# A change to a kernel

A Trainium2 kernel in raw Bass. Each change is traced through the code before it is run; then its result is given, and at the end why.

## The inputs

From the reference program:

~~~python
kernel_name = 'mk_hybrid_d1_jaxref_r8_30f164'
~~~

The reference program's inputs, by name, type and shape:

~~~text
L0_attn_a_x: float32 [8, 256, 128]
L0_attn_a_Qw: float32 [128, 128]
L0_attn_a_Kw: float32 [128, 128]
L0_attn_a_Vw: float32 [128, 128]
L0_attn_b_W_DQ: float32 [64, 8]
L0_attn_b_W_UQ: float32 [8, 64]
L0_attn_b_W_DKV: float32 [128, 8]
L0_attn_b_W_UKV: float32 [16, 128]
L0_attn_b_W_QR: float32 [64, 8]
L0_attn_b_W_KR: float32 [64, 8]
L0_attn_b_W_O: float32 [8, 8]
L0_attn_b_q_norm_w: float32 [8]
L0_attn_b_k_norm_w: float32 [8]
L0_ffn_ln1_g: float32 [128]
L0_ffn_ln1_b: float32 [128]
L0_ffn_ln2_g: float32 [128]
L0_ffn_ln2_b: float32 [128]
L0_ffn_wq: float32 [128, 128]
L0_ffn_bq: float32 [128]
L0_ffn_wk: float32 [128, 128]
L0_ffn_bk: float32 [128]
L0_ffn_wv: float32 [128, 128]
L0_ffn_bv: float32 [128]
L0_ffn_wo: float32 [128, 128]
L0_ffn_bo: float32 [128]
L0_ffn_gate_w: float32 [128, 8]
L0_ffn_gate_b: float32 [8]
L0_ffn_w1: float32 [8, 128, 512]
L0_ffn_b1: float32 [8, 512]
L0_ffn_w2: float32 [8, 512, 128]
L0_ffn_b2: float32 [8, 128]
~~~

## The kernel

This version passes the check below. Parts that the changes do not touch are left out, as marked.

~~~python
from contextlib import ExitStack
import concourse.bass as bass
from concourse import mybir
F32 = mybir.dt.float32
BF16 = mybir.dt.bfloat16
I32 = mybir.dt.int32
ALU = mybir.AluOpType
ACT = mybir.ActivationFunctionType
AX_X = mybir.AxisListType.X
P = 128
B, S = 8, 256
T = B * S
NT = T // P
CH = 512
NC = T // CH
H, DH = 16, 8
E, F = 8, 512
# ... lines 18 to 24 stand in the diff
SLOTS = 3
AHEAD = 8
SLOT = H * S
LN_EPS = 1e-5
RMS_EPS = 1.1920929e-07
NEG = -1e30
ONES16 = 0x3F803F80
HEAD_SCALE = DH ** -0.5
PB = P * S
QPARTS = 5
GC = 8 * DH + 8
def at_least(eng, sem, count):
    if isinstance(count, int) and count <= 0:
        return
    eng.wait_ge(sem, count)
def hybrid_block_kernel(nc, a, out):
    ctx = ExitStack()
    with ctx:
        ctx.enter_context(nc.allow_non_contiguous_dma("small weights are laid out on load"))
        def sb(name, shape, dt=F32):
            return ctx.enter_context(nc.sbuf_tensor(name, shape, dt))
        def sems(prefix, names):
            each = {n: ctx.enter_context(nc.semaphore(prefix + "_" + n)) for n in names.split()}
            return each
        q_parts = nc.dram_tensor("q_parts", (B, QPARTS, P * S), BF16, kind="Internal")
        k_parts = nc.dram_tensor("k_parts", (B, 3, P * S), BF16, kind="Internal")
        hat_rows = [nc.dram_tensor(f"hat_rows{i}", (T, 2 * P), F32, kind="Internal") for i in range(2)]
        moe_out = nc.dram_tensor("moe_out", (T, P), F32, kind="Internal")
        X = sb("X", [P, T])
        HAT = sb("HAT", [P, T])
        UV = sb("UV", [P, 2 * T])
        U, V = UV[:, 0:T], UV[:, T:2 * T]
        XT = sb("XT", [P, T])
        QP = sb("QP", [P, 3 * T], BF16)
        KP = sb("KP", [P, 3 * T], BF16)
        QS = sb("QS", [P, SLOTS * SLOT], BF16)
        KS = sb("KS", [P, SLOTS * SLOT], BF16)
        VP = sb("VP", [P, 2 * H * 32])
        PR = sb("PR", [P, 8 * CH])
        OT = sb("OT", [P, S])
        OTOK = sb("OTOK", [P, S])
        RC = sb("RC", [P, S])
        RES, RES2 = (sb(n, [P, 2 * CH]) for n in ("RES", "RES2"))
        MN = sb("MN", [P, 2 * 2 * 8])
        MHL = sb("MHL", [P, 2 * 2 * 16], BF16)
        MT = sb("MT", [16, 2 * S], BF16)
        W1 = sb("W1", [P, E * F])
        W2 = sb("W2", [P, E * F])
        B1C = sb("B1C", [P, E * FC])
        B2R = sb("B2R", [P, E * P])
        wa = {n: sb("a_" + n, [P, P]) for n in ("Qw", "Kw", "Vw")}
        WN = RES[:, 0:2 * P]
        WQ, WK, WV, WO = (sb(n, [P, P]) for n in ("WQ", "WK", "WV", "WO"))
        GW = sb("GW", [P, E])
        GBR = sb("GBR", [P, E])
        BVR = sb("BVR", [P, P])
        BOR = sb("BOR", [P, P])
        COLS = sb("COLS", [P, 8])
        BQ, BK, G1, BE1, G2, BE2, QNW, KNW = (COLS[:, i:i + 1] for i in range(8))
        EPS = sb("EPS", [P, 3])
        TABLE = sb("TABLE", [P, 2])
        BDQK = sb("BDQK", [P, 2 * P])
        BDQ, BDK = BDQK[:, 0:P], BDQK[:, P:2 * P]
        BDG, BDV, BDO = (sb(n, [P, P]) for n in ("BDG", "BDV", "BDO"))
        SMALL = sb("SMALL", [P, 64])
        IDF = sb("IDF", [P, P])
        IDB = sb("IDB", [P, P], BF16)
        MSK = sb("MSK", [P, 2 * P], BF16)
        TRI = sb("TRI", [P, P], BF16)
        ONB = sb("ONB", [P, P], BF16)
        SELT = sb("SELT", [P, GC])
        BLK = sb("BLK", [P, P])
        BLKP = sb("BLKP", [P, P])
        BLKO = sb("BLKO", [P, P])
        REV = sb("REV", [P, E1])
        UPTO = sb("UPTO", [P, E * E])
        J128 = sb("J128", [P, NT])
        I24 = sb("I24", [P, NR])
        IOTA = sb("IOTA", [P, P])
        COL = sb("COL", [P, 1])
        ST = sb("ST", [P, NT * 6])
        tok = {n: sb("t_" + n, [P, NT]) for n in ("a", "b", "mean", "var", "std", "rstd", "c", "rt", "nm", "rs")}
        R = {n: RES[:, i * P:(i + 1) * P] for i, n in enumerate(("lg", "eq", "hw", "slot"))}
# ... lines 108 to 114 left out
        CMP = RC[:, 0:NR * (E - 1)]
        CMPU = RES[:, 4 * P:4 * P + NR * (E - 1)]
        EXF, TAF = (sb(n, [P, NR]) for n in ("EXF", "TAF"))
        EXI = sb("EXI", [P, NR], I32)
        TAU = sb("TAU", [P, NR], I32)
# ... lines 120 to 123 left out
        OWN = sb("OWN", [P, NR])
# ... lines 125 to 133 left out
        XST, YS, W1S, MIDT = ([PR[:, o + i * w:o + (i + 1) * w] for i in range(n)]
                              for o, w, n in ((0, P, 2), (2 * P, P, NY), ((NY + 2) * P, F, 2), ((NY + 10) * P, F, 2)))
        XROW = [UV[:, 2 * i * P:(2 * i + 2) * P] for i in range(NT)]
        XS, YROW = ([x[:, h * P:(h + 1) * P] for x in XROW] for h in range(2))
# ... lines 138 to 140 left out
        PAIR1 = KP[:, NT * 2 * NT:NT * 2 * NT + NT * NR]
        B1R = RES2[0:E * FC, 0:P]
        HITF = KP[:, NT * 2 * NT + NT * NR:NT * 3 * NT + NT * NR].rearrange("p (t i) -> p t i", i=NT)
# ... lines 144 to 173 left out
        def phase_end(eng, own, k):
            eng.drain().then_inc(own, 1)
            for other in (ph["pe"], ph["act"], ph["dve"], ph["pool"], ph["sp"]):
                if other is not own:
# ... lines 178 to 260 left out
        def transpose_act(act, s, gain=None, bias=None, chunks=range(NC)):
            for c in chunks:
                act.wait_ge(s["xt_ps"], c + 1)
                dst = XT[:, c * CH:(c + 1) * CH]
                if gain is None:
# ... lines 266 to 415 left out
        def next_pe(pe, s, core, b, n):
            if n == 4:
                c = next_chunk(b, 5)
                if c is not None:
# ... lines 420 to 424 left out
                if c is not None:
# ... lines 426 to 430 left out
            if n == 12:
                c = next_chunk(b, 4)
                if c is not None:
# ... lines 434 to 439 left out
                if c is not None:
# ... lines 441 to 443 left out
        def next_out(pe, s, b, u):
            if u == 0:
                c = next_chunk(b, 5)
                if c is not None:
                    pe.wait_ge(s["r2"], 2 * c + 1)
                c = next_chunk(b, 6)
                if c is not None:
                    pe.wait_ge(s["v_ev"], c + 1)
            else:
                c = next_chunk(b, 4)
                if c is not None:
                    pe.wait_ge(s["xt"], c + 1)
                c = next_chunk(b, 5)
                if c is not None:
# ... lines 458 to 460 left out
        def next_act(act, s, b, n):
# ... lines 462 to 468 left out
            if n == 6:
                c = next_chunk(b, 4)
                if c is not None:
# ... lines 472 to 480 left out
                if c is not None:
# ... lines 482 to 488 left out
                if c is not None:
                    act.wait_ge(s["v_ps"], c + 1)
                    act.activation(V[:, c * CH:(c + 1) * CH], bank[5][:, :], ACT.Copy).then_inc(s["v_ev"], 1)
            if n == 10:
                c = next_chunk(b, 5)
                if c is not None:
                    second(c, 0)
            if n == 14:
                c = next_chunk(b, 4)
                if c is not None:
# ... lines 499 to 502 left out
                if c is not None:
                    first_part(c, 1)
            if n == 2:
                c = next_chunk(b, 6)
                if c is not None:
                    second(c, 1)
        def next_dve(dve, s, core, b, n):
# ... lines 510 to 521 left out
            if c is not None:
# ... lines 523 to 561 left out
            if c is not None:
# ... lines 563 to 566 left out
        def next_pool(pool, s, b, r):
# ... lines 568 to 574 left out
            if c is not None and r == 2:
                third(c, 0)
            c = next_chunk(b, 6)
            if c is not None:
# ... lines 579 to 584 left out
            if c is not None:
# ... lines 586 to 594 left out
        def core_pe(pe, s, merged):
# ... lines 596 to 600 left out
            def scores(b, n):
# ... lines 602 to 611 left out
                for qt in range(2):
                    last = pe.matmul(dst[:, qt * S:(qt + 1) * S], QS[0:SHIFT, bass.ds(slot_of(b) + n * S + qt * P, P)],
                                     KS[0:SHIFT, bass.ds(slot_of(b) + n * S, S)], start=True, stop=True)
                last.then_inc(s["scored"], 1)
            def causal_scores(b, g, j):
# ... lines 617 to 621 left out
                for i in range(n):
                    o = slot_of(b) + (first + i) * S
                    pe.matmul(bank[m % 2][:, i * w:(i + 1) * w], QS[0:SHIFT, bass.ds(o + qt * P, P)],
                              KS[0:SHIFT, bass.ds(o, w)], start=i == 0, stop=False)
# ... lines 626 to 628 left out
            def shifted(b, n):
# ... lines 630 to 635 left out
                for kt in range(2):
                    lo = P if causal(b) and kt else 0
                    d = dst[:, kt * S:kt * S + S - lo]
                    last = pe.matmul(d, KS[:, bass.ds(slot_of(b) + n * S + kt * P, P)],
                                     QS[:, bass.ds(slot_of(b) + n * S + lo, S - lo)],
# ... lines 641 to 925 left out
        def core_sp(sp, s, parts, merged):
            batches = 2 * B if merged else B
            def store_next(c):
# ... lines 929 to 932 left out
                sp.dma_start(bass.AP(k_parts, 6 * c * PB, [[S, P], [PB, 6], [1, S]]),
                             KP[:, 6 * c * S:6 * (c + 1) * S].rearrange("p (x s) -> p x s", s=S)).then_inc(stored, 16)
                for b in (2 * c, 2 * c + 1):
                    for first, n in ((0, 3), (3, 2)):
                        sp.dma_start(bass.AP(q_parts, (QPARTS * b + first) * PB, [[S, P], [PB, n], [1, S]]),
                                     QP[:, 3 * b * S:(3 * b + n) * S].rearrange("p (i s) -> p i s", s=S))\
                            .then_inc(stored, 16)
            def store_parts(c):
                sp.wait_ge(s_pre["q_done"], 2 * (c + 1))
                sp.dma_start(bass.AP(k_parts, 6 * c * PB, [[S, P], [PB, 6], [1, S]]),
                             KP[:, 6 * c * S:6 * (c + 1) * S].rearrange("p (x s) -> p x s", s=S)).then_inc(parts[c], 16)
                for b in (2 * c, 2 * c + 1):
                    for first, n in ((0, 3), (3, 2)):
                        sp.dma_start(bass.AP(q_parts, (QPARTS * b + first) * PB, [[S, P], [PB, n], [1, S]]),
                                     QP[:, 3 * b * S:(3 * b + n) * S].rearrange("p (i s) -> p i s", s=S))\
                            .then_inc(parts[c], 16)
            def store_batch(b, stored):
                sp.dma_start(bass.AP(k_parts, 3 * b * PB, [[S, P], [PB, 3], [1, S]]),
                             KP[:, 3 * b * S:3 * (b + 1) * S].rearrange("p (x s) -> p x s", s=S)).then_inc(stored, 16)
                for first, n in ((0, 3), (3, 2)):
                    sp.dma_start(bass.AP(q_parts, (QPARTS * b + first) * PB, [[S, P], [PB, n], [1, S]]),
# ... lines 954 to 967 left out
            def rows_in(b, lo, hi, sem):
                o = slot_of(b)
                for i in range(3):
                    rows = slice(3 * DH * i, 3 * DH * (i + 1))
                    sp.dma_start(QS[rows, o + lo:o + hi],
                                 bass.AP(q_parts, (QPARTS * (b % B) + i) * PB + lo, [[SLOT, 3 * DH], [1, hi - lo]])).then_inc(sem, 16)
                    sp.dma_start(KS[rows, o + lo:o + hi],
                                 bass.AP(k_parts, 3 * (b % B) * PB + lo, [[SLOT, 3 * DH], [1, hi - lo]])).then_inc(sem, 16)
# ... lines 976 to 986 left out
            for b in range(SLOTS, batches):
                load(b)
                if merged:
                    c = next_chunk(b, B - 1)
                    if c is not None:
# ... lines 992 to 1081 left out
        def expert_reg(eng, i):
            return eng.value_load(EXI[0:1, i:i + 1], min_val=0, max_val=E - 1)
        def ffn_post_pe(pe, s, turn, first_layer):
# ... lines 1085 to 1113 left out
            def pair_sums():
                pe.wait_ge(s["pair1"], 1)
                for t in range(NT):
                    last = pe.matmul(bank[5][:, 0:NR], SLOT1[:, t * P:(t + 1) * P],
                                     PAIR1[:, t * NR:(t + 1) * NR], start=(t == 0), stop=(t == NT - 1))
# ... lines 1119 to 1123 left out
            for k in range(NR + 2):
# ... lines 1125 to 1130 left out
                if 0 <= i < NR:
# ... lines 1132 to 1141 left out
                if 0 <= i < NR:
# ... lines 1143 to 1145 left out
                    for c in range(FC):
                        last = pe.matmul(bank[6 + i % 2][:, 0:P], MIDT[i % 2][:, c * P:(c + 1) * P],
                                         W2[:, bass.ds(e * F + c * P, P)], start=(c == 0), stop=(c == FC - 1))
                    last.then_inc(s["down"], 1)
            pe.wait_ge(s["out"], NR)
            if first_layer:
                pe.wait_ge(s["back0"], 16)
        def ffn_post_act(act, s):
# ... lines 1154 to 1157 left out
            for k in range(NR + 1):
# ... lines 1159 to 1163 left out
                if i < NR:
                    tau = act.value_load(TAU[0:1, i:i + 1], min_val=0, max_val=NT - 1)
                    act.wait_ge(s["x_tb"], min(i, NT - 1) + 1)
                    at_least(act, s["up"], i - 1)
                    act.activation(XST[i % 2], XALL[:, bass.ds(tau * P, P)], ACT.Copy).then_inc(s["x_k"], 1)
# ... lines 1169 to 1172 left out
        def ffn_post_dve(dve, s, turn, first_layer):
# ... lines 1174 to 1180 left out
            def over_t(row):
                return row.rearrange("p (o e) -> p o e", o=1).to_broadcast([P, NT, E])
# ... lines 1183 to 1185 left out
            hot = te(HOTB[:, :])
            dve_then(dve, dve.tensor_tensor(lg, te(bank[4][:, 0:P]), over_t(GBR[:, :]), ALU.add))
            dve_then(dve, dve.tensor_reduce(out=TOP[:, :], in_=lg, axis=AX_X, op=ALU.max))
            dve_then(dve, dve.tensor_tensor(eq, lg, over_e(TOP[:, :]), ALU.is_equal))
            dve_then(dve, dve.tensor_tensor(eq, eq, over_t(REV[:, 0:E]), ALU.mult))
            dve_then(dve, dve.tensor_reduce(out=TOP[:, :], in_=eq, axis=AX_X, op=ALU.max))
            dve.tensor_tensor(hot, over_e(TOP[:, :]), over_t(REV[:, 0:E]), ALU.is_equal).then_inc(s["hot"], 1)
            dve_then(dve, dve.tensor_tensor(G9[:, :].rearrange("p (t e) -> p t e", e=E1),
                                            TOP[:, :].rearrange("p (t o) -> p t o", o=1).to_broadcast([P, NT, E1]),
                                            REV[:, :].rearrange("p (o e) -> p o e", o=1).to_broadcast([P, NT, E1]),
                                            ALU.is_gt))
            with nc.allow_low_precision(reason="counts of at most 16 tiles"):
                below = dve.tensor_reduce(out=CNT9[:, :], in_=G9[:, :].rearrange("p (t e) -> p e t", e=E1), axis=AX_X,
                                          op=ALU.add)
            below.then_inc(s["below"], 1)
            dve.wait_ge(s["prefix"], 1)
            dve_then(dve, dve.tensor_tensor(sl, te(bank[5][:, 0:P]), hot, ALU.mult))
            dve.tensor_copy(SLSE[:, NT:], bank[5][:, P:P + E1])
            dve_then(dve, dve.tensor_reduce(out=SLSE[:, 0:NT], in_=sl, axis=AX_X, op=ALU.add))
            dve_then(dve, dve.tensor_copy(SLOTI[:, :], SLSE[:, :]))
            dve_then(dve, dve.tensor_scalar(HII[:, :], SLOTI[:, :], 7, None, ALU.arith_shift_right))
            dve_then(dve, dve.tensor_copy(HIF[:, :], HII[:, :]))
            dve_then(dve, dve.scalar_tensor_tensor(out=LOF[:, :], in0=HIF[:, :], scalar=-float(P), in1=SLSE[:, :],
                                                   op0=ALU.mult, op1=ALU.add))
            first, within = HIF[:, NT:NT + E], LOF[:, NT:NT + E]
            hit = TILE1.rearrange("p (t k i) -> p t k i", k=2, i=NT)
            dve.tensor_scalar(RT_["u"][:, :], within, 0.0, None, ALU.is_gt)
            dve_then(dve, dve.tensor_tensor(HITF, HIF[:, 0:NT].rearrange("p (t o) -> p t o", o=1).to_broadcast([P, NT, NT]),
                                            I24[:, 0:NT].rearrange("p (o i) -> p o i", o=1).to_broadcast([P, NT, NT]),
                                            ALU.is_equal))
            dve.tensor_scalar(hit[:, :, 0, :], HITF, COL[:, :], None, ALU.mult)
            dve.tensor_tensor(hit[:, :, 1, :], HITF,
                              J128[:, :].rearrange("p (t o) -> p t o", o=1).to_broadcast([P, NT, NT]),
                              ALU.mult).then_inc(s["tile1"], 1)
            for c in range(NC):
                dve.tensor_tensor(SLOT1[:, c * CH:(c + 1) * CH].rearrange("p (t s) -> p t s", s=P),
                                  LOF[:, 4 * c:4 * c + 4].rearrange("p (t o) -> p t o", o=1).to_broadcast([P, 4, P]),
                                  IOTA[:, :].rearrange("p (o s) -> p o s", o=1).to_broadcast([P, 4, P]),
                                  ALU.is_equal).then_inc(s["slot1"], 1)
            upto = lambda x: x.rearrange("p (e j) -> p e j", j=E)
            dve_then(dve, dve.tensor_tensor(upto(RC[:, 0:E * E]), upto(UPTO[:, :]),
                                            RT_["u"][:, :].rearrange("p (o j) -> p o j", o=1).to_broadcast([P, E, E]),
                                            ALU.mult))
            dve_then(dve, dve.tensor_reduce(out=RT_["w"][:, :], in_=upto(RC[:, 0:E * E]), axis=AX_X, op=ALU.add))
            dve.wait_ge(s["sums"], 1)
            dve.tensor_copy(GIDS[:, :], bank[4][:, 0:NT]).then_inc(s["gids"], 1)
            def by_pair(x):
                return x.rearrange("p (k j) -> p k j", j=E - 1)
            def over_k(row):
                return row.rearrange("p (o j) -> p o j", o=1).to_broadcast([P, NR, E - 1])
            dve_then(dve, dve.tensor_tensor(RT_["c"][:, :], first, RT_["w"][:, :], ALU.add))
            dve_then(dve, dve.tensor_tensor(by_pair(CMP), over_k(RT_["c"][:, 1:E]),
                                            I24[:, :].rearrange("p (k o) -> p k o", o=1).to_broadcast([P, NR, E - 1]),
                                            ALU.is_le))
            dve.tensor_tensor(by_pair(CMPU), by_pair(CMP), over_k(RT_["u"][:, 1:E]), ALU.mult)
            dve_then(dve, dve.tensor_reduce(out=EXF[:, :], in_=by_pair(CMP), axis=AX_X, op=ALU.add))
            dve.tensor_copy(EXI[:, :], EXF[:, :]).then_inc(s["experts"], 1)
            dve_then(dve, dve.tensor_reduce(out=TAF[:, :], in_=by_pair(CMPU), axis=AX_X, op=ALU.add))
            dve_then(dve, dve.tensor_tensor(TAF[:, :], I24[:, :], TAF[:, :], ALU.subtract))
            dve.tensor_scalar(TAU[:, :], TAF[:, :], float(NT - 1), None, ALU.min).then_inc(s["taus"], 1)
            dve.wait_ge(s["experts"], 1)
            if first_layer:
                dve.wait_ge(ld["moe"], 48)
            expert = [expert_reg(dve, i) for i in range(2)]
            def first_weights(i):
                at_least(dve, s["up"], i - 1)
                dve.tensor_copy(W1S[i % 2], W1[:, bass.ds(expert[i] * F, F)]).then_inc(s["w1"], 1)
            first_weights(0)
            first_weights(1)
            dve_then(dve, dve.tensor_tensor(hw, hot, over_t(RT_["w"][:, :]), ALU.mult))
            dve_then(dve, dve.tensor_reduce(out=KAP[:, :], in_=hw, axis=AX_X, op=ALU.add))
            dve_then(dve, dve.tensor_tensor(KAP[:, :], KAP[:, :], HIF[:, 0:NT], ALU.add))
            dve.tensor_tensor(PAIR1.rearrange("p (t i) -> p t i", i=NR),
                              KAP[:, :].rearrange("p (t o) -> p t o", o=1).to_broadcast([P, NT, NR]),
                              I24[:, :].rearrange("p (o i) -> p o i", o=1).to_broadcast([P, NT, NR]),
                              ALU.is_equal).then_inc(s["pair1"], 1)
            def own_rows():
                dve.wait_ge(s["pair_sums"], 1)
                dve_then(dve, dve.tensor_copy(OWN[:, :], bank[5][:, 0:NR]))
            def evict(i):
# ... lines 1266 to 1276 stand in the diff
                i = k - 1
                if i < NR:
                    dve.wait_ge(s["up"], i + 1)
                    at_least(dve, s["down"], i - 1)
                    bias = B1C[:, bass.ds(expert[i] * FC, FC)].rearrange("p (c o) -> p c o", o=1)
                    dve.tensor_tensor(MIDT[i % 2].rearrange("p (c t) -> p c t", t=P),
                                      bank[2 + i % 2][:, :].rearrange("p (c t) -> p c t", t=P),
                                      bias.to_broadcast([P, FC, P]), ALU.add).then_inc(s["mid"], 1)
                i = k + 1
                if i < NR:
                    expert.append(expert_reg(dve, i))
# ... lines 1288 to 1298 stand in the diff
            for i in range(NT):
                at_least(pool, s["x_t"], i - AHEAD + 1)
                pool.indirect_dma_start(XROW[i], None, bass.AP(hr, 0, [[2 * P, T], [1, 2 * P]]),
                                        bass.IndirectOffsetOnAxis(GIDS[:, i:i + 1], 0)).then_inc(rows[f"in{i}"], 16)
            for i in range(NT):
                pool.wait_ge(s["y"], i + E)
                pool.indirect_dma_start(bass.AP(dst, 0, [[P, T], [1, P]]),
                                        bass.IndirectOffsetOnAxis(GIDS[:, i:i + 1], 0), YROW[i], None)\
                    .then_inc(rows["out"], 16)
        def ffn_post_sp(sp, s, turn, hr, last_layer):
            def store(src, half, c):
                sp.dma_start(bass.AP(hr, 2 * c * CH * P + half * P, [[2 * P, P], [2 * P * P, CH // P], [1, P]]),
                             src[:, c * CH:(c + 1) * CH].rearrange("p (t c) -> p t c", c=P)).then_inc(rows["stored"], 16)
            sp.wait_ge(s["xu"], EARLY // 4)
            for c in range(EARLY // 4):
                store(X, 1, c)
            for c in range(NC):
                sp.wait_ge(s["v_hat"], 4 * c + 4)
                store(HAT, 0, c)
            sp.wait_ge(s["xu"], NC)
            store(X, 1, NC - 1)
            sp.wait_ge(rows["stored"], 32 * NC * (turn + 1))
            sp.wait_ge(rows["out"], 16 * NT * (turn + 1))
            if not last_layer:
                for c in range(NC):
                    sp.dma_start(X[:, c * CH:(c + 1) * CH].rearrange("p (t c) -> p t c", c=P),
                                 bass.AP(moe_out, c * CH * P, [[P, P], [P * P, CH // P], [1, P]])).then_inc(s[f"back{c}"], 16)
        def b_small_pe(pe):
            pe.wait_ge(prep["repeated"], 1)
            pe.matmul(bank[7][:, 0:P], TWS[0:64, 0:P], TWS[0:64, P:2 * P], start=True, stop=True)
            pe.matmul(bank[7][:, P:2 * P], TWS[:, 2 * P:3 * P], TWS[:, 3 * P:4 * P], start=True, stop=True)
            pe.matmul(bank[7][:, 2 * P:3 * P], TWS[0:64, 4 * P:5 * P], TWS[0:64, 5 * P:6 * P], start=True, stop=True)
            pe.matmul(bank[7][:, 3 * P:4 * P], TWS[:, 2 * P:3 * P], TWS[:, 6 * P:7 * P], start=True, stop=True)\
                .then_inc(prep["product"], 1)
        GROUPS = NT // 2
        QKB, VB, TB = (7, 0, 3), (1, 2), (4, 3, 2, 4)
        def b_pre_pe(pe, s):
            def x_turned(c):
                pe.wait_ge(s["hat"], 4 * c + 4)
                if c == NC - 1:
                    pe.wait_ge(s["r2"], 1)
                for i in range(4):
                    last = pe.transpose(bank[TB[c]][:, i * P:(i + 1) * P], hat_(4 * c + i), IDF[:, :])
                last.then_inc(s["xt_ps"], 1)
            def queries_keys(g):
                c = g // 2
                pe.wait_ge(s["xt"], c + 1)
                at_least(pe, s["scaled"], g - 2)
                for i in range(2):
                    last = pe.matmul(bank[QKB[g % 3]][:, i * S:(i + 1) * S], tile_(XT, 2 * g + i), BDQK[:, :],
                                     start=True, stop=True)
                last.then_inc(s["qk_ps"], 1)
            def products(g):
                queries_keys(g)
                half_values(g)
            def half_values(g):
                c = g // 2
                if g % 2 == 0:
                    at_least(pe, s["v_ev"], c - 1)
                if g == 2:
                    pe.wait_ge(s["xt"], 3)
                for i in range(2):
                    o = (2 * (g % 2) + i) * P
                    last = pe.matmul(bank[VB[c % 2]][:, o:o + P], tile_(XT, 2 * g + i), BDV[:, :],
                                     start=True, stop=True)
                if g % 2:
                    last.then_inc(s["v_ps"], 1)
            warm(pe, WARM)
            x_turned(0)
            products(0)
            products(1)
            x_turned(1)
            queries_keys(2)
            b_pre_turn(pe, s, 0)
            x_turned(2)
            b_pre_turn(pe, s, 1)
            half_values(2)
            products(3)
            products(4)
            x_turned(3)
# ... lines 1379 to 1562 left out
        def _(sp):
            for sem, t, n in ((ld["x"], 0, 4), (ld["x_rest"], 4, NT - 4)):
                sp.dma_start(tile_(X, t, n).rearrange("p (t c) -> p t c", c=P),
                             bass.AP(a["x"].tensor, t * P * P, [[P, P], [P * P, n], [1, P]])).then_inc(sem, 16)
            for n in ("Qw", "Kw", "Vw"):
                sp.dma_start(wa[n][:, :], a[n]).then_inc(ld["wa"], 16)
            def column(dst, name, dims, first=0):
                sp.dma_start(dst, bass.AP(a[name].tensor, first, dims)).then_inc(ld["small"], 16)
            def repeated(dst, name, n, sem):
                sp.dma_start(dst, bass.AP(a[name].tensor, 0, [[0, P], [1, n]])).then_inc(sem, 16)
            for dst, name in ((WN[:, 0:P], "wq"), (WN[:, P:2 * P], "wk"), (WV[:, :], "wv")):
                sp.dma_start(dst, a[name]).then_inc(ld["ffn"], 16)
            sp.dma_start(B1R, bass.AP(a["b1"].tensor, 0, [[P, E * FC], [1, P]])).then_inc(ld["b1"], 16)
            for g in range(2):
                sp.dma_start(WO[64 * g:64 * g + 64, :],
                             bass.AP(a["wo"].tensor, 16 * g * P, [[32 * P, 4], [P, 16], [1, P]])).then_inc(ld["ffn"], 16)
# ... lines 1579 to 1597 left out
            sp.dma_start(W1[:, :].rearrange("p (e f) -> p e f", f=F),
                         bass.AP(a["w1"].tensor, 0, [[F, P], [P * F, E], [1, F]])).then_inc(ld["moe"], 16)
            sp.dma_start(W2[:, :].rearrange("p (g n) -> p g n", n=P),
                         bass.AP(a["w2"].tensor, 0, [[P, P], [P * P, E * FC], [1, P]])).then_inc(ld["moe"], 16)
# ... lines 1602 to 1619 left out
        def _(pool):
# ... lines 1621 to 1653 left out
            done(pool.iota(I24[:, :], [[1, NR]], base=0, channel_multiplier=0, allow_small_or_imprecise_dtypes=True))
# ... lines 1655 to 1767 left out
~~~

## The check

Each version is built for the chip and then run in the instruction-level simulator with its race detector on. The run must end, and the outputs must be finite and agree with the reference within bounds. A version can fail by a data race, a semaphore race, a deadlock, NaN or inf, wrong values, a read of memory that it has not written, or a refusal by the build. The simulator fills memory that was never written with NaN and refuses most reads of bytes that still belong to an earlier tile. The race detector takes semaphore waits and drains, with what follows from them, as order. Queue order serves between TensorE's matmuls and transposes, except in the row-tile case below; on another engine it does not order a compute instruction's write after an earlier compute instruction's read, whatever the distance. It also counts as data races, when nothing orders them, two engines on one PSUM bank and 32-partition quadrant, reads included; two matmuls from different row tiles of one tiling mode into one bank and quadrant; and two Pool instructions in which different Q7 cores both read or both write the same 16 partitions, the cores being counted from each operand's start partition. A wait on an engine's compute instruction covers its earlier compute instructions. Most reads of SBUF or PSUM bytes last written under another tensor's name are refused, padding included.

## Change 1, to the kernel above

~~~diff
--- before.py
+++ after.py
@@ -18,7 +18,7 @@
 FC = F // P
 NR = NT + E - 1
 SHIFT = P - 2
-NY = 2
+NY = 3
 E1 = E + 1
 WARM = 16
 DENSE = 12
@@ -1266,11 +1266,12 @@
                 dve.wait_ge(s["down"], i + 1)
                 dve.tensor_tensor(YS[i % NY], bank[6 + i % 2][:, 0:P], B2R[:, bass.ds(expert[i] * P, P)], ALU.add)\
                     .then_inc(s["out"], 1)
-            def add_own(i):
-                tau = dve.value_load(TAU[0:1, i:i + 1], min_val=0, max_val=NT - 1)
+            def tile_reg(i):
+                return dve.value_load(TAU[0:1, i:i + 1], min_val=0, max_val=NT - 1)
+            def add_own(i, tau):
                 dve.wait_ge(s["out"], i + 1)
                 at_least(dve, s["y"], i)
-                row = UV[:, bass.ds(tau * (2 * P) + P, P)]
+                row = YROW[NT - 1] if tau is None else UV[:, bass.ds(tau * (2 * P) + P, P)]
                 dve.scalar_tensor_tensor(out=row, in0=YS[i % NY], scalar=OWN[:, i:i + 1], in1=row,
                                          op0=ALU.mult, op1=ALU.add).then_inc(s["y"], 1)
             for k in range(1, NR + 2):
@@ -1288,11 +1289,17 @@
                     first_weights(i)
                 if k == 2:
                     own_rows()
-                if k >= 3:
-                    add_own(k - 3)
+                if 3 <= k <= NR:
+                    tau = tile_reg(k - 3)
+                if k == NR:
+                    next_tau = tile_reg(k - 2)
                 if k >= 2:
                     evict(k - 2)
-            add_own(NR - 1)
+                if 3 <= k <= NR:
+                    add_own(k - 3, tau)
+                if k == NR:
+                    add_own(k - 2, next_tau)
+            add_own(NR - 1, None)
         def ffn_post_pool(pool, s, turn, hr, dst):
             pool.wait_ge(rows["stored"], 32 * NC * (turn + 1))
             pool.wait_ge(s["gids"], 1)
~~~

### Trace

1. Hunks in order.
   - `NY = 2` becomes 3. It feeds the `YS, W1S, MIDT` views of `PR` and the index `YS[i % NY]`.
   - `add_own(i)` is split into `tile_reg(i)`, a DVE register load from `TAU`, and `add_own(i, tau)`. With `tau is None` the row is `YROW[NT - 1]`.
   - In the DVE loop `for k in range(1, NR + 2)`, loads come before `evict(k - 2)` and `add_own(k - 3, tau)` after it. Trip `k == NR` runs two adds, and the tail call is `add_own(NR - 1, None)`.
   - Touched: `YS`, `UV`, `OWN`, `TAU`, banks 6 and 7 (read), and semaphores `out`, `y`, `down`.

2. Layout of `PR`, which is `8 * CH` = 4096 columns. `XST` takes 0:256. `YS` starts at 2P with three slots, 256:640. `W1S` starts at `(NY + 2) * P` = 640, two slots of 512, to 1664. `MIDT` starts at `(NY + 10) * P` = 1664, to 2688. The four views stay disjoint and inside 4096. They remain views of the one tensor `PR`, so no bytes change tensor name. Columns 2560:2688 are newly used by this phase. Another view of `PR` there would have to be in the left-out lines; the printed lines show none.

3. Trip counts. NR = 16 + 8 - 1 = 23, so k runs 1 to 24. Evicts run at k = 2..24, giving i = 0..22. Adds at `3 <= k <= NR` give i = 0..20. At k = 23 the extra add gives i = 21, and the tail gives i = 22. Each index occurs once and in order. `out` still ends at 23 and `y` at 23. The Pool wait `pool.wait_ge(s["y"], i + E)` asks at most 15 + 8 = 23, so the count closes.

4. Is the tail row right for every routing? `TAU` is `I24` minus the sum of `CMPU`, capped at 15. `CMPU` is `CMP` times `u` over j = 1..7, seven flags at most. For pair 22 the value is therefore at least 22 - 7 = 15, and the cap makes it exactly 15. `YROW` is the h = 1 half of `XROW`, so `YROW[15]` is `UV[:, 31P:32P]`. The dynamic form `tau * (2 * P) + P` with 15 gives 30P + P = 31P. The two are the same bytes, whatever the inputs. Pair 21 can be 14 or 15, and it still uses a loaded register.

5. Is a `YS` slot overwritten while an add still reads it? On DVE a write after an earlier read needs a wait.
   - k = 5: `evict(3)` writes `YS[0]`, last read by `add_own(0)`. `add_own(1)` at k = 4 issued `at_least(dve, s["y"], 1)`, so `add_own(0)` is complete.
   - Middle, k = 12: `evict(10)` writes `YS[1]`, read by `add_own(7)`. The last add issued is 8, which waited y >= 8, so adds 0..7 are complete.
   - k = 23: `evict(21)` writes `YS[0]`, read by `add_own(18)`. `add_own(19)` at k = 22 waited y >= 19, which covers 18.
   - k = 24: `evict(22)` writes `YS[1]`, read by `add_own(19)`. `add_own(21)` waited y >= 21, which covers 19.

   With two slots this order would need add k - 4 complete at trip k, while only k - 5 is proven. The third slot supplies exactly that missing trip.

6. Does each add see its `YS` data? `add_own(i)` waits `out` >= i + 1, and `evict` increments `out` on the write itself. At k = 23, `add_own(21)` follows `evict(21)` in the same trip and waits `out` >= 22. The tail waits 23 after `evict(22)`. The Trainium skill says the DVE drain alone does not make a same-engine read-after-write safe; here the semaphore does.

7. Consecutive adds may share a row, for example pairs 20, 21 and 22 all on tile 15. `add_own(i)` waits y >= i, so all earlier adds are complete: 20 for add 20, 21 for add 21, 22 for the tail. Read-modify-write of the row is ordered, with the static address as with the dynamic one.

8. Could Pool scatter a row before its last add? Row 14 is released at y >= 22, meaning adds 0..21 are complete, and pair 22 is on row 15 by step 4. Row 15 is released at 23. For row t, a pair on tile t has index at most t + 7, so y >= t + 8 suffices. The adds keep their order, so the bound is unaffected.

9. Is the row loaded before an add touches it? The gather fills `XROW[i]`, both halves. ACT waits `x_tb` >= `min(i, NT - 1) + 1` before the copy for pair i, and that pair's up, mid and down products come before `out` = i + 1. Pair i lies on tile at most min(i, 15), so the load precedes the add if the left-out lines that raise `x_tb` follow the gather. The adds keep their `out` threshold, so the change removes no link.

10. `TAU` loads. `TAU` is written by a DVE `tensor_scalar` that increments `taus`. Is it complete before the first `tile_reg(0)` at k = 3? `dve_then` on the `hw` and `KAP` instructions comes after it and before the loop. The helper's body is left out, but its use between dependent instructions is as a wait on the instruction passed, and such a wait covers earlier DVE work. The load moves only within trip 3, so this holds. `EXI[0:1, i:i+1]` is loaded in the same form.

11. Registers. `tau` now stays live across `evict`, which uses `expert[k - 2]`. At a middle trip k the live values are experts k - 2 to k + 1 and `tau`, five, as in the old order where `tau` was loaded before the evict. At k = 23 the live set is experts 21 and 22, `tau` and `next_tau`, four. DVE's loads from `TAU` drop from 23 to 22. No new pressure appears. `tau` and `next_tau` come from separate loads, as the many live `expert` values do.

12. Deadlock. At trip k, DVE now waits `down` >= k - 1 before add k - 3. `down` for pair k - 2 needs `mid`(k - 2), issued at trip k - 1, and an `out` threshold for reuse of banks 6 and 7. At k = 23, `mid`(22) has already been issued in that trip. The printed consumer of `y` besides DVE is the Pool scatter, which the printed PE, ACT and DVE loops do not await. After its loop PE waits on `pe.wait_ge(s["out"], NR)`, which evicts still satisfy, and in the first layer then on `back0`. Some PE waits are left out, but nothing printed makes `down`(k - 2) depend on add k - 3.

13. Operand legality. The tail's `scalar_tensor_tensor` has `YS[1]`, `YROW[15]` and a `[P, 1]` slice of `OWN`, all SBUF fp32 from partition 0. No quadrant mismatch arises, and `OWN[:, 22:23]` is inside NR columns, written by `own_rows()` at k = 2. The evict reads only its one PSUM input, bank 6 or 7, after `down`.

14. Weighing. No fault is met on the printed lines. The riskiest new access is the write of `YS[i % NY]` ahead of the previous add. It closes by `at_least(dve, s["y"], i)` in the earlier add together with `NY = 3`. The constant tail row closes by the seven-flag bound in step 4. What remains is an unseen user of `PR` at 2560:2688. The forecast is that the version passes.

Verdict before the run: it passes the check (chance of passing: 90 in 100).

### Result

The version passed the check. It also gave the right result on a Trainium2 chip.

## Why change 1 passed

A near version failed with a data race:

~~~text
RaceCondition: Single-core race (core 0)
WRITE(PR) without proper synchronization with prior op READ(PR) which is DVE instruction #454, but this WRITE is only synchronized with DVE instructions through #451.
Prior Instruction I-5141 : DVE TensorScalarPtr out=[dt.float32@UV_set:R[DVE_tmp_5139][[4096, 128], [1, 128]]] in=[dt.float32@PR_set+256:[[4096, 128], [1, 128]], dt.float32@OWN_set:[[23, 128], [1, 1]], dt.float32@UV_set:R[DVE_tmp_5139][[4096, 128], [1, 128]]] op0=AluOpType.mult reverse0=False op1=AluOpType.add reverse1=False apply_transpose=False is_tensor_scalar_addr=False is_scalar_tensor_tensor=True is_tensor_tensor_scan=False negate_second_output=False  update:S[e_y]++1
[cut]
~~~

From that version to this one:

~~~diff
--- before.py
+++ after.py
@@ -19,5 +19,5 @@
 NR = NT + E - 1
 SHIFT = P - 2
-NY = 2
+NY = 3
 E1 = E + 1
 WARM = 16
~~~

The easiest place to break is the reuse of a `YS` slot, because `evict(k - 2)` now precedes `add_own(k - 3, tau)`. When `evict(k - 2)` issues, for k from 4 to `NR`, the last add issued is k - 4 (at k = `NR + 1` it is k - 3, by the extra add). Its `at_least(dve, s["y"], i)` proves only adds 0 to k - 5 complete. With `NY = 3` the slot was last read by add k - 5, so that wait covers it.

With `NY = 2` the slot was last read by add k - 4, which nothing covers. The near version's message shows this: DVE instruction #454 reads `PR_set+256`, which is `YS[0]`, with `OWN_set` at offset 0, so it is `add_own(0)`. The racing write is not named; it is likely `evict(2)`, the next writer of `YS[0]` with two slots. The only differing line is `NY`.

The deciding rule is the check's: off TensorE, queue order does not order a compute instruction's write after an earlier compute instruction's read. In the starting kernel two slots sufficed because `add_own(k - 3)` stood before `evict(k - 2)`, and its wait y >= k - 3 covered add k - 4.

The constant last row also holds: seven flags and the cap `float(NT - 1)` make `TAU` 15 for pair 22, and `YROW[15]` is `UV[:, 31P:32P]`.

The trace in hindsight. Step 5 decided it: at trip k add k - 5 is proven complete, which is enough for three slots and not for two, since two need add k - 4; the near version's message bears this out at the first reuse. Step 2 left open another user of `PR` columns 2560:2688, step 9 rested on the left-out lines that raise `x_tb`, step 10 on the unprinted body of `dve_then`, and step 12 on unseen PE waits. The pass settles these for the simulator's check, and the chip run gave the right result.

To carry over. When a software-pipelined loop moves a buffer's next write ahead of the previous trip's read, recount which read the last issued wait proves complete, and compare it with the reader of the slot under the buffer count. Here moving the evict ahead of the add cost exactly one more slot.
